# A change to a kernel

A Trainium2 kernel in Tile for eight cores. Each change is traced through the code before it is run; then its result is given, and at the end why.

## The inputs

From the reference program:

~~~python
kernel_name = 'mk_sandwich_d1_jaxref_r8_531cce'
~~~

The reference program's inputs, by name, type and shape, before any split over the cores:

~~~text
L0_attn_x: bfloat16 [4, 1024, 128]
L0_attn_wq: bfloat16 [128, 32]
L0_attn_bq: bfloat16 [32]
L0_attn_wqc: bfloat16 [32, 0]
L0_attn_bqc: bfloat16 [0]
L0_attn_wqr: bfloat16 [128, 128]
L0_attn_bqr: bfloat16 [128]
L0_attn_wkv: bfloat16 [128, 32]
L0_attn_bkv: bfloat16 [32]
L0_attn_wkr: bfloat16 [128, 128]
L0_attn_bkr: bfloat16 [128]
L0_attn_wkc: bfloat16 [32, 0]
L0_attn_bkc: bfloat16 [0]
L0_attn_wv: bfloat16 [32, 128]
L0_attn_bv: bfloat16 [128]
L0_attn_wo: bfloat16 [128, 128]
L0_attn_bo: bfloat16 [128]
L0_ffn_ln_scale: bfloat16 [128]
L0_ffn_ln_bias: bfloat16 [128]
L0_ffn_gate_w: bfloat16 [8, 128]
L0_ffn_Wg: bfloat16 [8, 128, 256]
L0_ffn_Wu: bfloat16 [8, 128, 256]
L0_ffn_Wd: bfloat16 [8, 256, 128]
L0_ffn_sWg: bfloat16 [128, 256]
L0_ffn_sWu: bfloat16 [128, 256]
L0_ffn_sWd: bfloat16 [256, 128]
~~~

## The kernel

This version passes the check below.

~~~python
import math
import numpy as np
import ml_dtypes
import concourse.bass as bass
import concourse.tile as tile
from concourse import mybir
F32 = mybir.dt.float32
BF16 = mybir.dt.bfloat16
ACT = mybir.ActivationFunctionType
ALU = mybir.AluOpType
NE = 8
SCALE = 1.0 / math.sqrt(8.0)
def input_shard_spec():
    return {"L0_attn_x": (("core_a", "core_b"), None, None)}
def _tables():
    inv = 1.0 / 10000.0 ** (np.arange(0, 128, 2, dtype=np.float32) / 128)
    ang = np.arange(1024, dtype=np.float32)[:, None] * inv[None, :]
    emb = np.concatenate([ang, ang], axis=-1)
    cos = np.cos(emb).T.astype(np.float32)
    sin = np.sin(emb).T.astype(np.float32)
    sin[:64] *= -1.0
    cs = np.stack([cos, sin], axis=1)
    own = cs.reshape(128, 2, 4, 128, 2)
    csk = cs.reshape(128, 2, 4, 256)
    csm = np.stack([np.concatenate([csk, own[..., h]], axis=3).transpose(0, 2, 1, 3)
                    for h in range(2)])
    i = np.arange(128)[:, None] % 64
    k = np.arange(128)[None, :]
    ml = np.stack([np.where((k - h + 1) // 2 - 1 == i, -30000.0, 0.0) for h in range(2)])
    mr = (i >= np.arange(64)[None, :]).astype(np.float32)
    dm = np.concatenate([ml, np.stack([mr, mr])], axis=2)
    bf = ml_dtypes.bfloat16
    return csm.astype(bf), dm.astype(bf)
def kernel(tc, ins, outs):
    nc = tc.nc
    out = outs[0]
    g = {k: ins["L0_" + k] for k in (
        "attn_x", "attn_wqr", "attn_bqr", "attn_wkv", "attn_bkv", "attn_wkr", "attn_bkr",
        "attn_wv", "attn_bv", "attn_wo", "attn_bo", "ffn_ln_scale", "ffn_ln_bias",
        "ffn_gate_w", "ffn_Wg", "ffn_Wu", "ffn_Wd", "ffn_sWg", "ffn_sWu", "ffn_sWd")}
    x = g["attn_x"]
    csm_np, dm_np = _tables()
    csm_d = nc.inline_tensor(csm_np, name="csm_tab")
    dm_d = nc.inline_tensor(dm_np, name="dm_tab")
    idb_d = nc.inline_tensor(np.eye(128).astype(ml_dtypes.bfloat16), name="idb_tab")
    idf_d = nc.inline_tensor(np.eye(128).astype(np.float32), name="idf_tab")
    pm = np.zeros((128, 8), np.float32)
    for p in range(128):
        pm[p, (p // 8) % 8] = 1.0
    pm_d = nc.inline_tensor(np.repeat(pm[:, :, None], 128, axis=2).astype(ml_dtypes.bfloat16), name="pm_tab")
    half = nc.sync.partition_id() % 2
    half_pe = nc.tensor.partition_id() % 2
    from contextlib import ExitStack
    with ExitStack() as es:
        cst = es.enter_context(tc.sbuf_pool(name="cst", bufs=1))
        wrk = es.enter_context(tc.sbuf_pool(name="wrk", bufs=2))
        hpool = es.enter_context(tc.sbuf_pool(name="hp", bufs=4))
        ppool = es.enter_context(tc.sbuf_pool(name="pp", bufs=8))
        big = es.enter_context(tc.psum_pool(name="big", bufs=2))
        accp = es.enter_context(tc.psum_pool(name="accp", bufs=1))
        gup = es.enter_context(tc.psum_pool(name="gup", bufs=2))
        sml = es.enter_context(tc.psum_pool(name="sml", bufs=1))
        def T(shape, dt, name):
            return cst.tile(shape, dt, name=name)
        xk = T([128, 8, 128], BF16, "xk")
        xr = x[0].rearrange("(j p) e -> p j e", p=128)
        idb = T([128, 128], BF16, "idb")
        wk = T([128, 192], BF16, "wk")
        wq = T([128, 192], BF16, "wq")
        csm = T([128, 4, 2, 384], BF16, "csm")
        brow = T([128, 4, 192], BF16, "brow")
        oneb = T([128, 256], BF16, "oneb")
        rowb = T([10, 128], BF16, "rowb")
        wkv = T([128, 128], BF16, "wkv")
        wv = T([128, 128], BF16, "wv")
        xo = T([128, 4, 128], BF16, "xo")
        dm = T([128, 192], BF16, "dm")
        pmk = T([128, 8, 128], BF16, "pmk")
        idf = T([128, 128], F32, "idf")
        wob = T([128, 128], BF16, "wob")
        bo1 = T([1, 128], BF16, "bo1")
        vz = T([128, 8, 4, 160], BF16, "vz")
        epsc = T([128, 1], F32, "epsc")
        dum = T([128, 1], F32, "dum")
        EN = mybir.EngineType
        ends = {}
        def later(inst, eng):
            tc.add_manual_dep(inst.ins, ends[eng].ins.name, NOSYNC, reason="after the head")
            return inst
        NOSYNC = mybir.DependencyInfo(mybir.DependencyClass.NoSync, mybir.DependencyReason.DATA)
        with tc.manual_schedule(engines={EN.DVE, EN.PE, EN.Activation, EN.Pool}):
            nc.vector.memset(epsc[:], 1e-5)
            nc.vector.memset(oneb[:], 1.0)
            nc.gpsimd.memset(brow[:].bitcast(F32), 0.0)
            nc.gpsimd.memset(wkv[:], 0.0)
            nc.gpsimd.memset(wv[:], 0.0)
            dps = sml.tile([128, 512], F32, name="dps", tag="sml")
            nc.tensor.matmul(dps[:, 0:128], lhsT=oneb[:, 0:128], rhs=oneb[:].rearrange("p (a w) -> p a w", a=2)[:, bass.ds(half_pe, 1), :], start=True, stop=True)
            for n in range(22):
                nc.tensor.matmul(dps[:, 0:256], lhsT=oneb[:, 0:128], rhs=oneb[:], start=True, stop=True)
            for j in range(8):
                nc.vector.memset(vz[:, j].bitcast(F32), 0.0)
            mhalf = T([128, 8], F32, "mhalf")
            nc.gpsimd.memset(mhalf[:], -0.5)
            nc.sync.dma_start(out=xk[:, 0:2, :], in_=xr[:, 0:2, :])
            nc.scalar.activation(dum[:], epsc[:], ACT.Gelu)
            nc.sync.dma_start(out=xk[:, 2:4, :], in_=xr[:, 2:4, :])
            nc.sync.dma_start(out=wk[:, 0:128], in_=g["attn_wkr"][:, :])
            nc.gpsimd.dma_start(out=brow[0:1, 0, 0:128], in_=g["attn_bkr"][:].unsqueeze(0))
            nc.gpsimd.dma_start(out=brow[0:1, 1, 0:128], in_=g["attn_bqr"][:].unsqueeze(0))
            nc.sync.dma_start(out=wq[:, 0:128], in_=g["attn_wqr"][:, :])
            nc.scalar.dma_start(out=xk[:, 4:8, :], in_=xr[:, 4:8, :])
            nc.scalar.dma_start(out=idb[:], in_=idb_d[:, :])
            nc.gpsimd.dma_start(out=brow[0:1, 2, 0:32], in_=g["attn_bkv"][:].unsqueeze(0))
            nc.gpsimd.dma_start(out=brow[0:1, 3, 0:128], in_=g["attn_bv"][:].unsqueeze(0))
            nc.sync.dma_start(out=csm[:, 0], in_=csm_d[bass.ds(half, 1), :, 0].squeeze(0))
            nc.scalar.dma_start(out=wkv[:, 0:32], in_=g["attn_wkv"][:, :])
            nc.sync.dma_start(out=csm[:, 1], in_=csm_d[bass.ds(half, 1), :, 1].squeeze(0))
            nc.sync.dma_start(out=wv[0:32, :], in_=g["attn_wv"][:, :])
            nc.sync.dma_start(out=pmk[:], in_=pm_d[:, :, :])
            nc.sync.dma_start(out=csm[:, 2:4], in_=csm_d[bass.ds(half, 1), :, 2:4].squeeze(0))
            nc.sync.dma_start(out=dm[:], in_=dm_d[bass.ds(half, 1), :, :].squeeze(0))
            nc.sync.dma_start(out=wob[:], in_=g["attn_wo"][:, :])
            nc.sync.dma_start(out=bo1[:], in_=g["attn_bo"][:].unsqueeze(0))
            nc.sync.dma_start(out=rowb[0:8, :], in_=g["ffn_gate_w"][:, :])
            nc.sync.dma_start(out=rowb[8:9, :], in_=g["ffn_ln_scale"][:].unsqueeze(0))
            nc.sync.dma_start(out=rowb[9:10, :], in_=g["ffn_ln_bias"][:].unsqueeze(0))
            nc.sync.dma_start(out=xo[:], in_=x[0].rearrange("(c p h) e -> h p c e", p=128, h=2)[bass.ds(half, 1)].squeeze(0))
            nc.sync.dma_start(out=idf[:], in_=idf_d[:, :])
            WG = T([128, 9, 256], BF16, "WG")
            WU = T([128, 9, 256], BF16, "WU")
            WD = T([128, 9, 2, 128], BF16, "WD")
            nc.sync.dma_start(out=WG[:, 8, :], in_=g["ffn_sWg"][:, :])
            nc.sync.dma_start(out=WU[:, 8, :], in_=g["ffn_sWu"][:, :])
            nc.sync.dma_start(out=WD[:, 8], in_=g["ffn_sWd"][:, :].rearrange("(i p) d -> p i d", p=128))
            nc.sync.dma_start(out=WG[:, 0:8, :], in_=g["ffn_Wg"].rearrange("n e i -> e n i"))
            nc.sync.dma_start(out=WU[:, 0:8, :], in_=g["ffn_Wu"].rearrange("n e i -> e n i"))
            for i in range(2):
                nc.sync.dma_start(out=WD[:, 0:8, i, :], in_=g["ffn_Wd"][:, 128 * i:128 * i + 128, :].rearrange("n p d -> p n d"))
            st = T([128, 8, 6], F32, "st")
            mv = T([128, 8, 2], F32, "mv")
            rs = T([128, 8], F32, "rs")
            sd = T([128, 8], F32, "sd")
            xn = T([128, 8, 128], BF16, "xn")
            xnT = T([128, 8, 128], BF16, "xnT")
            xnv = xnT[:].rearrange("p j (r h) -> p j h r", h=2)
            kq = T([128, 4, 384], BF16, "kq")
            qz = T([128, 8, 512], BF16, "qz")
            ckv = T([128, 1024], BF16, "ckv")
            gelus = []
            slow = [False]
            kqm = T([128, 3, 384], BF16, "kqm")
            kqx = T([128, 3], F32, "kqx")
            hb = T([128, 16], BF16, "hb")
            gflag = T([1, 1], mybir.dt.int32, "gflag")
            def bound():
                later(nc.vector.tensor_tensor(kqm[:, 0:2], kq[:, 0:2, :], kq[:, 2:4, :], ALU.max), "DVE")
                nc.vector.tensor_tensor(kqm[:, 2], kqm[:, 0], kqm[:, 1], ALU.max)
                nc.vector.reduce_max(kqx[:], kqm[:, 2].rearrange("p (n w) -> p n w", w=128), axis=mybir.AxisListType.X)
                later(nc.gpsimd.memset(hb[:], 0.0), "Pool")
                for i in range(2):
                    later(nc.gpsimd.tensor_copy(hb[64 * i:64 * i + 64, 8 * i:8 * i + 8], pmk[64 * i:64 * i + 64, :, 0]), "Pool")
                nc.vector.tensor_scalar(kqx[:], kqx[:], 1.0e15, 0.25, ALU.min, ALU.max)
                nc.gpsimd.tensor_tensor(yb[0][:, 128:130], kqx[:, 0:2], kqx[:, 2:3].to_broadcast([128, 2]), ALU.mult)
            def verdict():
                bd = sml.tile([16, 16], F32, name="bd", tag="sml")
                nc.tensor.matmul(bd[:], lhsT=hb[:], rhs=ev[0][:, :, 128:130], start=True, stop=True)
                over = wrk.tile([16, 16], F32, name="over")
                cnt = wrk.tile([16, 1], F32, name="cnt")
                nc.vector.tensor_scalar(over[:], bd[:], 60.0 * math.sqrt(8.0), None, ALU.is_gt)
                nc.vector.reduce_sum(cnt[:], over[:], axis=mybir.AxisListType.X)
                yield
                tot = sml.tile([1, 1], F32, name="tot", tag="sml")
                nc.tensor.matmul(tot[:], lhsT=cnt[:], rhs=ones[0:16, 0:1], start=True, stop=True)
                nc.vector.tensor_copy(gflag[:], tot[:])
                yield
            def st_stats(s):
                for j in (2 * s, 2 * s + 1):
                    nc.vector.bn_stats(st[:, j, :], xk[:, j, :])
                for j in (2 * s, 2 * s + 1):
                    nc.vector.bn_aggr(mv[:, j, :], st[:, j, :])
                sl = slice(2 * s, 2 * s + 2)
                nc.vector.tensor_scalar(sd[:, sl], mv[:, sl, 1], 1e-5, None, ALU.add)
                ends["Pool"] = nc.gpsimd.tensor_tensor(rs[:, sl], sd[:, sl], mhalf[:, 0:2], ALU.pow)
            tps = {}
            def st_norm(s):
                sl = slice(2 * s, 2 * s + 2)
                pool_, tag_ = ((gup, "gu"), (gup, "gu"), (accp, "acc"), (sml, "sml"))[s]
                tp = tps[s] = pool_.tile([128, 2, 128], BF16, name="tp", tag=tag_)
                for i in range(2):
                    j = 2 * s + i
                    nc.vector.tensor_scalar(xn[:, j, :], xk[:, j, :], mv[:, j, 0:1], rs[:, j:j + 1], ALU.subtract, ALU.mult)
                    nc.tensor.transpose(tp[:, i, :], xn[:, j, :], idb[:])
            Ms, bbs, vvs, ts = {}, {}, {}, {}
            def st_xnT(s):
                nc.scalar.copy(xnT[:, 2 * s:2 * s + 2, :], tps[s][:])
            def st_mm(s):
                bb = bbs[s] = gup.tile([128, 512], F32, name="bb", tag="gu")
                M = Ms[s] = big.tile([128, 2, 512], F32, name="M", tag="big")
                for i in (1, 0):
                    for (w_, n, c0, wd, rhs) in ((wk, 0, 0, 256, xnT[:, 2 * s:2 * s + 2, :]),
                                                 (wq, 1, 256, 128, xnv[:, 2 * s:2 * s + 2, bass.ds(half_pe, 1), :])):
                        o = bb[:, c0:c0 + wd] if i else M[:, 0, c0:c0 + wd]
                        nc.tensor.matmul(o, lhsT=w_[:, 64 * i:64 * i + 128], rhs=rhs, start=True, stop=False)
                        nc.tensor.matmul(o, lhsT=brow[:, n, 64 * i:64 * i + 128], rhs=oneb[:, 0:wd], start=False, stop=True)
                nc.tensor.matmul(M[:, 1, 0:256], lhsT=wkv[:], rhs=xnT[:, 2 * s:2 * s + 2, :], start=True, stop=False)
                nc.tensor.matmul(M[:, 1, 0:256], lhsT=brow[:, 2, 0:128], rhs=oneb[:], start=False, stop=True)
            def st_bt(s):
                bt = hpool.tile([128, 384], BF16, name="bt")
                t1 = hpool.tile([128, 384], BF16, name="t1")
                t2 = hpool.tile([128, 384], BF16, name="t2")
                ts[s] = t1, t2
                nc.scalar.copy(bt[:], bbs[s][:, 0:384])
                ts[s] += (bt,)
                if s < 3:
                    ends["Pool"] = nc.gpsimd.tensor_tensor(t2[:], bt[:], csm[:, s, 1, :], ALU.mult)
            def st_t1(s):
                nc.vector.tensor_tensor(ts[s][0][:], Ms[s][:, 0, 0:384], csm[:, s, 0, :], ALU.mult)
            def st_add(s):
                if s == 3:
                    nc.vector.tensor_tensor(ts[s][1][:], ts[s][2][:], csm[:, s, 1, :], ALU.mult)
                nc.vector.tensor_add(ts[s][0][:], ts[s][0][:], ts[s][1][:])
            def st_kq(s):
                gelus.append(nc.scalar.activation(kq[:, s, :], ts[s][0][:], ACT.Gelu))
            def st_ckv(s):
                gelus.append(nc.scalar.activation(ckv[:, 256 * s:256 * s + 256], Ms[s][:, 1, 0:256], ACT.Gelu))
            def st_qz(s):
                nc.vector.tensor_tensor(qz[:, :, 128 * s:128 * s + 128], kq[:, s, 256:384].unsqueeze(1).to_broadcast([128, 8, 128]), pmk[:], ALU.mult)
            def st_v(s):
                if s % 2 == 0:
                    pool_, tag_ = ((accp, "acc"), (sml, "sml"))[s // 2]
                    vvs[s] = pool_.tile([128, 2, 2, 128], F32, name="vv", tag=tag_)
                    vvs[s + 1] = vvs[s]
                for i in range(2):
                    j = 2 * s + i
                    ends["PE"] = nc.tensor.matmul(vvs[s][:, s % 2, i, :], lhsT=ckv[:, 128 * j:128 * j + 128], rhs=wv[:], start=True, stop=True)
            def st_vz(s):
                for i in range(2):
                    j = 2 * s + i
                    ends["DVE"] = nc.vector.tensor_copy(vz[:, j].rearrange("p r (m w) -> p r m w", w=40)[:, :, :, 0:8],
                                          vvs[s][:, s % 2, i, :].rearrange("p (r m d) -> p r m d", r=4, m=4))
            def fill(n, pool_=sml, tag_="sml"):
                d = pool_.tile([128, 512], F32, name="dps", tag=tag_)
                for _ in range(n):
                    nc.tensor.matmul(d[:, 0:256], lhsT=oneb[:, 0:128], rhs=oneb[:], start=True, stop=True)
            st_stats(0)
            nc.gpsimd.tensor_copy(wk[:, 128:192], wk[:, 0:64])
            nc.gpsimd.tensor_copy(brow[0:1, 0:2, 128:192], brow[0:1, 0:2, 0:64])
            st_stats(1)
            nc.gpsimd.tensor_copy(wq[:, 128:192], wq[:, 0:64])
            st_norm(0)
            st_xnT(0)
            fill(2)
            st_stats(2)
            st_norm(1)
            st_xnT(1)
            st_mm(0)
            st_stats(3)
            st_norm(2)
            st_bt(0)
            st_xnT(2)
            st_mm(1)
            st_norm(3)
            st_t1(0)
            st_bt(1)
            st_ckv(0)
            st_xnT(3)
            st_mm(2)
            st_t1(1)
            st_add(0)
            st_bt(2)
            st_kq(0)
            fill(4, accp, "acc")
            st_ckv(1)
            st_mm(3)
            st_t1(2)
            st_add(1)
            st_bt(3)
            st_kq(1)
            st_ckv(2)
            st_v(0)
            fill(4)
            st_t1(3)
            st_add(2)
            st_qz(0)
            st_kq(2)
            st_ckv(3)
            st_v(1)
            st_add(3)
            st_kq(3)
            st_v(2)
            st_v(3)
            fill(4, gup, "gu")
            st_vz(0)
            st_qz(1)
            st_vz(1)
            st_qz(2)
            st_qz(3)
            st_vz(2)
            st_vz(3)
        em = T([128, 4, 32], BF16, "em")
        ones = T([128, 128], F32, "ones")
        ebase = T([128, 16], F32, "ebase")
        gco = T([128, 8], F32, "gco")
        mr8 = T([128, 4, 8], F32, "mr8")
        later(nc.gpsimd.memset(em[:], 0.0), "Pool")
        for m in range(4):
            later(nc.gpsimd.memset(em[:, m, 8 * m:8 * m + 8], 1.0), "Pool")
        later(nc.gpsimd.memset(ones[:], 1.0), "Pool")
        later(nc.gpsimd.memset(ebase[:], math.e), "Pool")
        later(nc.gpsimd.memset(mr8[:], 3.0e38), "Pool")
        later(nc.gpsimd.memset(gco[:, 0:2], 1.0 + 1e-5), "Pool")
        later(nc.gpsimd.memset(gco[:, 2:8], 1e-5), "Pool")
        wst = T([128, 6], F32, "wst")
        wmv = T([128, 2], F32, "wmv")
        wo32 = T([128, 128], F32, "wo32")
        bo32 = T([1, 128], F32, "bo32")
        colb = T([128, 10], F32, "colb")
        gws = T([128, 8], F32, "gws")
        gwl = T([128, 8], F32, "gwl")
        gcb = T([128, 8], F32, "gcb")
        bst = T([1, 6], F32, "bst")
        bob = T([128, 128], F32, "bob")
        bmv = T([1, 2], F32, "bmv")
        bvc = T([128, 1], F32, "bvc")
        def consts():
            later(nc.vector.bn_stats(wst[:], wob[:]), "DVE")
            nc.vector.bn_aggr(wmv[:], wst[:])
            nc.vector.tensor_scalar(wo32[:], wob[:], wmv[:, 0:1], None, ALU.subtract)
            later(nc.vector.bn_stats(bst[:], bo1[:]), "DVE")
            nc.vector.bn_aggr(bmv[:], bst[:])
            nc.vector.tensor_scalar(bo32[:], bo1[:], bmv[:, 0:1], None, ALU.subtract)
            cb_ps = sml.tile([128, 10], BF16, name="cb_ps", tag="sml")
            pe(nc.tensor.transpose(cb_ps[:], rowb[:], idb[0:10, 0:10]))
            nc.vector.tensor_copy(colb[:], cb_ps[:])
            yield
            bc_ps = sml.tile([128, 1], F32, name="bc_ps", tag="sml")
            pe(nc.tensor.matmul(bc_ps[:], lhsT=brow[:, 3, 0:128], rhs=oneb[:, 0:1], start=True, stop=True))
            nc.vector.tensor_copy(bvc[:], bc_ps[:])
            yield
            bw_ps = sml.tile([1, 128], F32, name="bw_ps", tag="sml")
            pe(nc.tensor.matmul(bw_ps[:], lhsT=bvc[:], rhs=wo32[:], start=True, stop=True))
            nc.vector.tensor_add(bo32[:], bo32[:], bw_ps[:])
            yield
            bb_ps = sml.tile([128, 128], F32, name="bb_ps", tag="sml")
            pe(nc.tensor.matmul(bb_ps[:], lhsT=ones[0:1, :], rhs=bo32[:], start=True, stop=True))
            nc.vector.tensor_copy(bob[:], bb_ps[:])
            nc.vector.tensor_scalar(gws[:], colb[:, 0:8], colb[:, 8:9], None, ALU.mult)
            nc.vector.tensor_scalar(gwl[:], colb[:, 0:8], colb[:, 9:10], None, ALU.mult)
            gc_ps = sml.tile([128, 8], F32, name="gc_ps", tag="sml")
            yield
            pe(nc.tensor.matmul(gc_ps[:], lhsT=ones[:], rhs=gwl[:], start=True, stop=True))
            nc.vector.tensor_copy(gcb[:], gc_ps[:])
            yield
            bound()
        yb = [T([128, 130 if c == 0 else 128], BF16, f"yb{c}") for c in range(4)]
        ev = [T([128, 8, 130 if c == 0 else 128], BF16, f"ev{c}") for c in range(4)]
        ysl = T([128, 4, 128], BF16, "ysl")
        evs = T([128, 8, 512], BF16, "evs")
        ccs = ExitStack()
        es.callback(ccs.close)
        cc = ccs.enter_context(tc.collective(replica_groups=[list(range(8))], shared_outs=[e_[:] for e_ in ev], sems=4))
        ov = out.rearrange("b (c p h) e -> c p b h e", p=128, h=2)
        def share(c):
            inc = cc.remote_dma_broadcast_einops(ev[c][:], yb[c][:], remote_sem=cc.sems[c], repeat="R p f -> S p R f")
            cc.wait_inc(cc.sems[c], inc, acquire=[ev[c][:]])
            if c < 3:
                stores(c, ev[c][:, :, 0:128])
        def stores(c, src):
            sv = src.rearrange("p (b h) e -> p b h e", h=2)
            if c == 0 or slow[0] and c < 3:
                for h in range(2):
                    (nc.gpsimd if slow[0] else nc.sync).dma_start(out=ov[c, :, :, h], in_=sv[:, :, h])
            else:
                nc.sync.dma_start(out=ov[c], in_=sv)
        def groups_of(c):
            per_m = [[(m, j, 2 * c if j <= 2 * c else 2 * c + 1, 128 if j <= 2 * c else 64) for j in range(2 * c + 2)] for m in range(4)]
            if c == 0:
                gs = [per_m[0] + per_m[1], per_m[2] + per_m[3]]
            elif c == 1:
                gs = per_m
            elif c == 2:
                gs = []
                for h in range(2):
                    gs += [per_m[2 * h][0:4], per_m[2 * h + 1][0:4], per_m[2 * h][4:6] + per_m[2 * h + 1][4:6]]
            else:
                gs = []
                for m in range(4):
                    gs += [per_m[m][0:4], per_m[m][4:8]]
            res = []
            for gr in gs:
                o, lst = 0, []
                for (m, j, q0, w) in gr:
                    lst.append((m, j, q0, w, o))
                    o += w
                res.append((lst, o))
            return res
        def emit_scores(c, lst, W):
            Ps = []
            for rp in range(2):
                S = big.tile([128, 2, 512], F32, name="S", tag="big")
                P = ppool.tile([128, 2, 512], BF16, name="P")
                for (m, j, q0, w, off) in lst:
                    for i in range(2):
                        pe(nc.tensor.matmul(S[:, i, off:off + w],
                                            lhsT=kq[64 * i:64 * i + 64, j // 2, 128 * (j % 2):128 * (j % 2) + 128],
                                            rhs=qz[64 * i:64 * i + 64, 4 * rp + m, 64 * q0:64 * q0 + w], start=True, stop=(j < 2 * c),
                                            skip_group_check=True))
                    if j >= 2 * c:
                        for i in range(2):
                            pe(nc.tensor.matmul(S[:, i, off:off + 64], lhsT=dm[64 * i:64 * i + 64, 0:128], rhs=dm[64 * i:64 * i + 64, 128:192],
                                                start=False, stop=True, skip_group_check=True))
                exps.append(nc.scalar.activation(P[:, :, 0:W], S[:, :, 0:W], ACT.Exp, scale=SCALE))
                ei = exps[-1]
                if c == 0:
                    for gi_ in gelus:
                        tc.add_manual_dep(ei.ins, gi_.ins.name, mybir.DependencyInfo(mybir.DependencyClass.NoSync, mybir.DependencyReason.DATA),
                                          reason="table order")
                Ps.append(P)
                yield Ps
        accs, started = {}, {}
        last_pe = [None]
        exps = []
        pe_order = [True]
        def pe(inst):
            if pe_order[0]:
                if last_pe[0] is not None:
                    tc.add_manual_dep(inst.ins, last_pe[0].ins.name, NOSYNC, reason="PE order")
                last_pe[0] = inst
            return inst
        def emit_av(c, lst, Ps, last):
            if c not in accs:
                accs[c] = accp.tile([128, 2, 128], F32, name="acc", tag="acc")
                started[c] = [False] * 4
            acc = accs[c]
            for idx, (m, j, q0, w, off) in enumerate(lst):
                c0 = 64 * (q0 - 2 * c)
                for t in range(2):
                    for r in range(4):
                        lw = vz[:, j, r, 32 * m:32 * m + 32] if t == 0 else em[:, m, :]
                        pe(nc.tensor.matmul(acc[32 * r:32 * r + 32, t, c0:128], lhsT=lw, rhs=Ps[r % 2][:, r // 2, off:off + w],
                                            start=not started[c][r], stop=(last and idx == len(lst) - 1 and t == 1),
                                            skip_group_check=True))
                        started[c][r] = True
        def ln_stats(src, name, sqrt=False):
            s6 = wrk.tile([128, 6], F32, name=name + "s6")
            m2 = wrk.tile([128, 2], F32, name=name + "m2")
            v = wrk.tile([128, 1], F32, name=name + "v")
            r_ = wrk.tile([128, 1], F32, name=name + "r")
            nc.vector.bn_stats(s6[:], src)
            nc.vector.bn_aggr(m2[:], s6[:])
            if sqrt:
                nc.scalar.activation(v[:], m2[:, 1:2], ACT.Sqrt, bias=epsc[:])
                nc.vector.reciprocal(r_[:], v[:])
            else:
                nc.vector.tensor_scalar(v[:], m2[:, 1:2], 1e-5, None, ALU.add)
                nc.gpsimd.tensor_tensor(r_[:], v[:], mhalf[:, 0:1], ALU.pow)
            return m2, r_
        fs = {}
        work = []
        finals = []
        def front(c, src, f):
            m2, r_ = ln_stats(src, "a")
            yield
            x1 = f["x1"] = wrk.tile([128, 128], F32, name="x1")
            nc.vector.scalar_tensor_tensor(x1[:], in0=src, scalar=r_[:], in1=xo[:, c, :], op0=ALU.mult, op1=ALU.add)
            m1, r1 = ln_stats(x1[:], "b")
            yield
            xf = f["xf"] = wrk.tile([128, 128], F32, name="xf")
            (nc.gpsimd if c < 3 else nc.vector).tensor_scalar(xf[:], x1[:], m1[:, 0:1], r1[:], ALU.subtract, ALU.mult)
            rv = wrk.tile([128, 1], F32, name="rv")
            r2 = f["r2"] = wrk.tile([128, 1], F32, name="r2")
            nc.gpsimd.tensor_tensor(rv[:], r1[:], r1[:], ALU.mult)
            nc.gpsimd.tensor_tensor(rv[:], rv[:], m1[:, 1:2], ALU.mult)
            nc.gpsimd.tensor_scalar(rv[:], rv[:], 1.0, 1e-5, ALU.mult, ALU.add)
            nc.gpsimd.tensor_tensor(r2[:], rv[:], mhalf[:, 0:1], ALU.pow)
            yield
        def project(oT):
            a_ps = sml.tile([128, 128], F32, name="a_ps", tag="sml")
            pe(nc.tensor.matmul(a_ps[:], lhsT=oT[:], rhs=wo32[:], start=True, stop=True))
            a_sb = wrk.tile([128, 128], F32, name="a_sb")
            nc.vector.tensor_add(a_sb[:], a_ps[:], bob[:])
            return a_sb
        def logits(c, f):
            lt = f["lt"] = wrk.tile([128, 16], F32, name="lt")
            nc.vector.scalar_tensor_tensor(lt[:, 0:8], in0=f["lg_ps"][:], scalar=f["r2"][:], in1=gcb[:], op0=ALU.mult, op1=ALU.add)
            nc.vector.max(lt[:, 8:16], lt[:, 0:8])
        def select(c, f):
            nsel = wrk.tile([128, 8], F32, name="nsel")
            msel = f["msel"] = wrk.tile([128, 8], F32, name="msel")
            nc.vector.tensor_copy(mr8[:, c, 0:2], f["lt"][:, 8:10])
            nc.vector.match_replace(out=nsel[:], in_to_replace=mr8[:, c, :], in_values=f["lt"][:, 0:8], imm_value=3.0e38)
            nc.vector.tensor_scalar(msel[:], nsel[:], 3.0e38, None, ALU.is_equal)
        def weights(f, ex):
            w = wrk.tile([128, 8], F32, name="w")
            s2 = wrk.tile([128, 1], F32, name="s2")
            nc.vector.scalar_tensor_tensor(w[:], in0=ex[:, 8:16], scalar=1.0, in1=gco[:], op0=ALU.mult, op1=ALU.mult, accum_out=s2[:])
            nc.vector.reciprocal(s2[:], s2[:])
            nc.vector.scalar_tensor_tensor(w[:], in0=ex[:, 0:8], scalar=s2[:], in1=f["msel"][:], op0=ALU.mult, op1=ALU.mult)
            f["w"] = w
        def guarded():
            slow[0] = True
            del work[:], tq[:], hq[:], finals[:]
            neg = T([128, 256], F32, "neg")
            msk = T([128, 2, 128], mybir.dt.uint32, "msk")
            mps = gup.tile([128, 512], F32, name="mps", tag="gu")
            nc.vector.memset(neg[:], -1.0e37)
            nc.vector.memset(msk[0:64, 1, :], 1)
            nc.vector.memset(msk[64:128, 0, :], 0)
            for a in range(2):
                nc.tensor.matmul(mps[64 * a:64 * a + 64, 0:128], lhsT=dm[64 * a:64 * a + 64, 128:192], rhs=dm[64 * a:64 * a + 64, 0:128], start=True, stop=True)
                nc.vector.tensor_scalar(msk[64 * a:64 * a + 64, a, :], mps[64 * a:64 * a + 64, 0:128], -1.0, None, ALU.is_lt)
            for c in range(4):
                nk = 2 * c + 2
                op = sml.tile([128, 2, 128], F32, name="oa_s", tag="sml")
                for m in range(4):
                    for r in range(4):
                        i, m8 = r // 2, 4 * (r % 2) + m
                        S = big.tile([128, 1024], F32, name="S_s", tag="big")
                        for s in range(c + 1):
                            nc.tensor.matmul(S[:, 256 * s:256 * s + 256], lhsT=qz[64 * i:64 * i + 64, m8, 128 * c:128 * c + 128],
                                             rhs=kq[64 * i:64 * i + 64, s, 0:256], start=True, stop=True)
                        nc.vector.copy_predicated(S[:, 256 * c:256 * c + 256], msk[:].rearrange("p a k -> p (a k)"), neg[:])
                        mx = wrk.tile([128, 1], F32, name="mx_s")
                        nc.vector.reduce_max(mx[:], S[:, 0:128 * nk], axis=mybir.AxisListType.X)
                        nc.vector.tensor_scalar(mx[:], mx[:], -SCALE, None, ALU.mult)
                        Pq = wrk.tile([128, 1024], BF16, name="P_s")
                        nc.scalar.activation(Pq[:, 0:128 * nk], S[:, 0:128 * nk], ACT.Exp, scale=SCALE, bias=mx[:])
                        pt = gup.tile([128, 8, 128], BF16, name="pt_s", tag="gu")
                        for j in range(nk):
                            nc.tensor.transpose(pt[:, j, :], Pq[:, 128 * j:128 * j + 128], idb[:])
                        Pk = wrk.tile([128, 8, 128], BF16, name="Pk_s")
                        nc.scalar.copy(Pk[:, 0:nk], pt[:, 0:nk])
                        for t in range(2):
                            for j in range(nk):
                                lw = vz[:, j, r, 32 * m:32 * m + 32] if t == 0 else em[:, m, :]
                                nc.tensor.matmul(op[32 * r:32 * r + 32, t, :], lhsT=lw, rhs=Pk[:, j, :], start=(m == 0 and t == 0 and j == 0),
                                                 stop=(m == 3 and t == 1 and j == nk - 1), skip_group_check=True)
                oa = wrk.tile([128, 2, 128], F32, name="oa")
                nc.vector.tensor_copy(oa[:], op[:])
                for _ in chain(c, oa):
                    pass
                while work or tq or hq:
                    unit_experts()
                while finals:
                    step(finals)
            with tc.collective(replica_groups=[list(range(8))], shared_outs=[evs[:]], sems=1) as c2:
                inc = c2.remote_dma_broadcast_einops(evs[:], ysl[:].rearrange("p c e -> p (c e)"), remote_sem=c2.sems[0], repeat="R p f -> S p R f")
                c2.wait_inc(c2.sems[0], inc, acquire=[evs[:]])
            for c in range(3):
                stores(c, evs[:, :, 128 * c:128 * c + 128])
            nc.vector.tensor_copy(ev[3][:], evs[:, :, 384:512])
        def chain(c, oa):
            f = fs[c] = {}
            rden = wrk.tile([128, 128], F32, name="rden")
            oT = wrk.tile([128, 128], F32, name="oT")
            nc.vector.reciprocal(rden[:, 0:64], oa[:, 1, 0:64])
            yield
            yield
            nc.vector.reciprocal(rden[:, 64:128], oa[:, 1, 64:128])
            nc.gpsimd.tensor_mul(oT[:], oa[:, 0, :], rden[:])
            yield
            yield
            yield
            yield
            yield
            a_sb = project(oT)
            fr = front(c, a_sb[:], f)
            next(fr)
            yield
            yield
            next(fr)
            yield
            yield
            next(fr)
            yield
            yield
            yield
            yield
            yield
            yield
            xfp = sml.tile([128, 128], F32, name="xfp", tag="sml")
            pe(nc.tensor.transpose(xfp[:], f["xf"][:], idf[:]))
            xfT = wrk.tile([128, 128], F32, name="xfT")
            xfb = f["xfb"] = wrk.tile([128, 128], BF16, name="xfb")
            nc.vector.tensor_copy(xfT[:], xfp[:])
            nc.vector.tensor_copy(xfb[:], xfT[:])
            yield
            work.extend((c, e) for e in (8, 0, 1, 2, 3, 4, 5, 6, 7))
            f["fo"] = [wrk.tile([128, 128], F32, name=f"fo{n}") for n in range(2)]
            f["used"] = [False, False]
            yield
            lg_ps = f["lg_ps"] = sml.tile([128, 8], F32, name="lg_ps", tag="sml")
            pe(nc.tensor.matmul(lg_ps[:], lhsT=xfT[:], rhs=gws[:], start=True, stop=True))
            logits(c, f)
            nmx = wrk.tile([128, 1], F32, name="nmx")
            nc.vector.tensor_scalar(nmx[:], f["lt"][:, 8:9], -1.0, None, ALU.mult)
            select(c, f)
            yield
            ex = wrk.tile([128, 16], F32, name="ex")
            nc.scalar.activation(ex[:], f["lt"][:], ACT.Exp, bias=nmx[:])
            yield
            yield
            yield
            weights(f, ex)
            yield
        def add_y(f, n, e, y):
            fo, used = f["fo"][n], f["used"]
            if e == 8 and not pe_order[0]:
                nc.scalar.copy(fo[:], y)
            elif e == 8:
                nc.vector.tensor_copy(fo[:], y)
            elif not used[n] and not pe_order[0]:
                nc.scalar.activation(fo[:], y, ACT.Copy, scale=f["w"][:, e:e + 1])
            elif not used[n]:
                nc.vector.tensor_scalar(fo[:], y, f["w"][:, e:e + 1], None, ALU.mult)
            else:
                nc.vector.scalar_tensor_tensor(fo[:], in0=y, scalar=f["w"][:, e:e + 1], in1=fo[:], op0=ALU.mult, op1=ALU.add)
            used[n] = True
        def down(y, h_, e_, first=True, last=True):
            for i in range(2):
                pe(nc.tensor.matmul(y, lhsT=h_[:, 128 * i:128 * i + 128], rhs=WD[:, e_, i, :], start=(first and i == 0), stop=(last and i == 1)))
        def gate_up(o, c, e, xu=None):
            xb = fs[c]["xfb"][:]
            for k_, W_, x_ in ((0, WG, xb), (1, WU, xb if xu is None else xu)):
                for i in range(2):
                    pe(nc.tensor.matmul(o[:, 256 * k_ + 128 * i:256 * k_ + 128 * i + 128], lhsT=W_[:, e, 128 * i:128 * i + 128], rhs=x_,
                                        start=True, stop=True))
        def final(c):
            f = fs[c]
            fo = f["fo"][0]
            if f["used"][1]:
                nc.vector.tensor_add(fo[:], fo[:], f["fo"][1][:])
            m3, r3 = ln_stats(fo[:], "c", c == 3 and not slow[0])
            yield
            eng = nc.gpsimd if c < 3 else nc.vector
            eng.tensor_scalar(fo[:], fo[:], m3[:, 0:1], r3[:], ALU.subtract, ALU.mult)
            eng.tensor_add(ysl[:, c] if slow[0] else yb[c][:, 0:128], fo[:], f["x1"][:])
            if not slow[0]:
                share(c)
            yield
        tq, hq = [], []
        def unit_experts():
            new, y = None, None
            if work:
                c, e = work.pop(0)
                gu = gup.tile([128, 512], F32, name="gu", tag="gu")
                gate_up(gu, c, e)
                th = hpool.tile([128, 256], BF16, name="th")
                nc.scalar.activation(th[:], gu[:, 0:256], ACT.Tanh, scale=0.5)
                new = (c, e, gu, th)
            if hq:
                c2, e2, h2 = hq.pop(0)
                y = sml.tile([128, 128], F32, name="y1", tag="sml")
                down(y[:], h2, e2)
            if tq:
                product()
            if y is not None:
                add_y(fs[c2], 0, e2, y[:])
                if e2 == 7:
                    finals.append(final(c2))
            if new:
                tq.append(new)
        def product():
            c1, e1, gu1, th1 = tq.pop(0)
            h1 = hpool.tile([128, 256], BF16, name="h1")
            nc.vector.scalar_tensor_tensor(h1[:], in0=th1[:], scalar=1.0, in1=gu1[:, 0:256], op0=ALU.add, op1=ALU.mult)
            nc.vector.scalar_tensor_tensor(h1[:], in0=h1[:], scalar=0.5, in1=gu1[:, 256:512], op0=ALU.mult, op1=ALU.mult)
            hq.append((c1, e1, h1))
        def step(q):
            while q:
                try:
                    return next(q[0]) or 0
                except StopIteration:
                    q.pop(0)
            return 0
        sets = [(c, lst, W, gi == len(groups_of(c)) - 1) for c in range(4) for gi, (lst, W) in enumerate(groups_of(c))]
        cg = [consts()]
        avq = []
        cq = []
        def flush_av(u):
            if avq and (u is None or avq[0][0] <= u):
                _, c, lst, Ps, last = avq.pop(0)
                emit_av(c, lst, Ps, last)
                if last and c < 3:
                    oa = wrk.tile([128, 2, 128], F32, name="oa")
                    nc.vector.tensor_copy(oa[:], accs[c][:])
                    cq.append(chain(c, oa))
        EN = mybir.EngineType
        u = 0
        warmups = {1: 8, 2: 0, 3: 0}
        for (c, lst, W, lastg) in sets:
            for rp, Ps in enumerate(emit_scores(c, lst, W)):
                if u in warmups:
                    if u == 1:
                        wps = gup.tile([128, 512], F32, name="wps", tag="gu")
                    for _ in range(warmups[u]):
                        pe(nc.tensor.matmul(wps[:, 0:256], lhsT=oneb[:, 0:128], rhs=oneb[:], start=True, stop=True))
                flush_av(u)
                if u >= 3:
                    step(cg)
                step(cq)
                step(cq)
                unit_experts()
                step(finals)
                u += 1
            h = (len(lst) + 1) // 2
            avq.append((u + 1, c, lst[:h], Ps, False))
            avq.append((u + 2, c, lst[h:], Ps, lastg))
        while avq:
            flush_av(None)
        while cq:
            step(cq)
        pe_order[0] = False
        with tc.manual_schedule(engines={EN.DVE, EN.PE, EN.Activation, EN.Pool}):
            def tail_experts(c, items, slots, scaled=()):
                f = fs[c]
                pairs = [items[i:i + 2] for i in range(0, len(items), 2)]
                ys = []
                acc = None
                slots = list(slots)
                def new_y():
                    slots.append(slots.pop(0))
                    pool_, tag_ = slots[-1]
                    return pool_.tile([128, 2, 128], F32, name="y", tag=tag_)
                def load(pair):
                    gu = big.tile([128, 2, 512], F32, name="gu2", tag="big")
                    for _ in range(dummies[0]):
                        nc.tensor.matmul(gu[:, 0, :], lhsT=qz[:, 0, 0:128], rhs=qz[:, 1, :], start=True, stop=True)
                    for n, e in enumerate(pair):
                        gate_up(gu[:, n], c, e, f["xs"][:, scaled.index(e), :] if e in scaled else None)
                    th = hpool.tile([128, 2, 256], BF16, name="th2")
                    nc.scalar.activation(th[:, 0:len(pair)], gu[:, 0:len(pair), 0:256], ACT.Silu)
                    return pair, gu, th
                def sums():
                    for n, e, y in ys.pop(0):
                        add_y(f, n, e, y)
                nxt = load(pairs.pop(0)) if pairs else None
                yield
                mine = [h for h in hq if h[0] == c]
                if mine:
                    y = new_y()
                    for n, (_, e_, h_) in enumerate(mine):
                        down(y[:, n, :], h_, e_)
                    ys.append([(n, e_, y[:, n, :]) for n, (_, e_, h_) in enumerate(mine)])
                loaded = [nxt] if nxt else []
                if pairs:
                    loaded.append(load(pairs.pop(0)))
                while loaded:
                    pair, gu, th = loaded.pop(0)
                    n2 = len(pair)
                    h1 = hpool.tile([128, 2, 256], BF16, name="h2")
                    nc.vector.tensor_mul(h1[:, 0:n2], th[:, 0:n2], gu[:, 0:n2, 256:512])
                    plain = [(n, e) for n, e in enumerate(pair) if e not in scaled]
                    if plain:
                        y = new_y()
                    for n, e in plain:
                        down(y[:, n, :], h1[:, n], e)
                    for n, e in enumerate(pair):
                        if e in scaled:
                            if acc is None:
                                acc = new_y()
                            down(acc[:, 0, :], h1[:, n], e, e == scaled[0], e == scaled[-1])
                    while scaled and ys and "w" not in f:
                        yield True
                    early = bool(scaled and ys)
                    if early:
                        sums()
                    if pairs:
                        while set(scaled) & set(pairs[0]) and "xs" not in f:
                            yield True
                        loaded.append(load(pairs.pop(0)))
                    yield
                    while len(ys) == 1 and "w" not in f:
                        yield True
                    if ys and not early:
                        sums()
                        yield
                    if plain:
                        ys.append([(n, e, y[:, n, :]) for n, e in plain])
                while "w" not in f:
                    yield True
                while ys:
                    if len(ys) == 1 and len(ys[0]) == 1 and f["used"][1]:
                        nc.vector.tensor_add(f["fo"][0][:], f["fo"][0][:], f["fo"][1][:])
                        f["used"][1] = False
                    sums()
                if acc is not None:
                    nc.vector.tensor_add(f["fo"][0][:], f["fo"][0][:], f["fo"][1][:])
                    f["used"][1] = False
                    nc.vector.tensor_add(f["fo"][0][:], f["fo"][0][:], acc[:, 0, :])
                yield from final(c)
            def tail_chain(c, warm):
                f = fs[c] = {}
                rden = wrk.tile([128, 128], F32, name="rden")
                oT = wrk.tile([128, 128], F32, name="oT")
                oa = accs[c]
                nc.vector.reciprocal(rden[:, 0:64], oa[:, 1, 0:64])
                nc.vector.reciprocal(rden[:, 64:128], oa[:, 1, 64:128])
                nc.vector.tensor_mul(oT[:], oa[:, 0, :], rden[:])
                warm(3)
                a_ps = sml.tile([128, 128], F32, name="a_ps", tag="sml")
                nc.tensor.matmul(a_ps[:], lhsT=oT[:], rhs=wo32[:], start=True, stop=True)
                d = accp.tile([128, 512], F32, name="dps", tag="acc")
                keep.append(d)
                yield 1
                a_sb = wrk.tile([128, 128], F32, name="a_sb")
                nc.vector.tensor_add(a_sb[:], a_ps[:], bob[:])
                vd = verdict()
                for n, _ in enumerate(front(c, a_sb[:], f)):
                    if n < 2:
                        next(vd)
                        yield 2 if n == 0 else 1
                spin(8)
                xfp = sml.tile([128, 128], F32, name="xfp", tag="sml")
                nc.tensor.transpose(xfp[:], f["xf"][:], idf[:])
                spin(5)
                xfT = wrk.tile([128, 128], F32, name="xfT")
                xfb = f["xfb"] = wrk.tile([128, 128], BF16, name="xfb")
                nc.vector.tensor_copy(xfT[:], xfp[:])
                nc.scalar.copy(xfb[:], xfp[:])
                xft = wrk.tile([128, 128], BF16, name="xft")
                nc.scalar.copy(xft[:], f["xf"][:])
                f["fo"] = [wrk.tile([128, 128], F32, name=f"fo{n}") for n in range(2)]
                f["used"] = [False, False]
                lg_ps = f["lg_ps"] = sml.tile([128, 8], F32, name="lg_ps", tag="sml")
                nc.tensor.matmul(lg_ps[:], lhsT=xfT[:], rhs=gws[:], start=True, stop=True)
                last = tail_experts(c, [8, 0, 1, 2, 3, 4, 5, 6, 7], [(sml, "sml"), (gup, "gu")], up_scaled)
                next(last)
                yield 1
                eq.append(last)
                logits(c, f)
                ex = wrk.tile([128, 16], F32, name="ex")
                dl = wrk.tile([128, 8], F32, name="dl")
                nc.vector.tensor_scalar(dl[:], f["lt"][:, 0:8], f["lt"][:, 8:9], None, ALU.subtract)
                nc.gpsimd.tensor_tensor(ex[:, 0:8], ebase[:, 0:8], dl[:], ALU.pow)
                select(c, f)
                yield 2
                next(last)
                spin(3)
                nc.vector.max(ex[:, 8:16], ex[:, 0:8])
                weights(f, ex)
                dg = wrk.tile([128, len(up_scaled), 128], BF16, name="dg")
                xs = f["xs"] = wrk.tile([128, len(up_scaled), 128], BF16, name="xs")
                for n, e in enumerate(up_scaled):
                    if n < 2:
                        nc.scalar.activation(dg[:, n, :], idb[:], ACT.Copy, scale=f["w"][:, e:e + 1])
                    else:
                        nc.vector.tensor_scalar(dg[:, n, :], idb[:], f["w"][:, e:e + 1], None, ALU.mult)
                for n, e in enumerate(up_scaled):
                    nc.tensor.matmul(keep[0][:, 128 * n:128 * n + 128], lhsT=xft[:], rhs=dg[:, n, :], start=True, stop=True)
                nc.scalar.copy(xs[:].rearrange("p n t -> p (n t)"), keep[0][:, 0:128 * len(up_scaled)])
                next(last)
                next(last)
                yield 0
            keep = []
            up_scaled = (4, 5, 6, 7)
            def spin(n):
                for _ in range(2 * n):
                    nc.tensor.matmul(keep[0][:, 0:128], lhsT=oneb[:, 0:128], rhs=oneb[:, 0:128], start=True, stop=True)
            def warm(n):
                d = gup.tile([128, 512], F32, name="dps", tag="gu")
                for _ in range(n):
                    nc.tensor.matmul(d[:, 0:512], lhsT=qz[:, 0, 0:128], rhs=qz[:, 1, :], start=True, stop=True)
            left = [e for (c_, e) in work]
            while tq:
                product()
            dummies = [0]
            eq = finals + [tail_experts(2, left, [(gup, "gu"), (gup, "gu")])]
            def piece():
                for gen in list(eq):
                    try:
                        if not next(gen):
                            return gen
                    except StopIteration:
                        eq.remove(gen)
                return None
            next(eq[-1])
            for n in tail_chain(3, warm):
                for _ in range(n):
                    piece()
            dummies[0] = 0
            while eq:
                piece()
        ccs.close()
        fl = nc.values_load(gflag[0:1, 0:1], min_val=0, max_val=256, skip_runtime_bounds_check_because="a count of 256 comparisons")
        with tc.If(fl > 0, preferred_fallthrough_block=False):
            guarded()
        stores(3, ev[3][:])
~~~

## The check

Each version is built for the chip and then run in the instruction-level simulator with its race detector on. The run must end, and the outputs must be finite and agree with the reference within bounds. A version can fail by a data race, a semaphore race, a deadlock, NaN or inf, wrong values, a read of memory that it has not written, or a refusal by the build. The simulator fills memory that was never written with NaN and refuses most reads of bytes that still belong to an earlier tile. Tile gives a tile its slot at its first write; tiles of one tag take their slots in the order in which the code first writes them, while other ready work may be reordered; a deadlock over slots is found when the kernel is built.

## Change 1, to the kernel above

~~~diff
--- before.py
+++ after.py
@@ -761,9 +761,9 @@
                             if acc is None:
                                 acc = new_y()
                             down(acc[:, 0, :], h1[:, n], e, e == scaled[0], e == scaled[-1])
-                    while scaled and ys and "w" not in f:
+                    while c == 3 and ys and "w" not in f:
                         yield True
-                    early = bool(scaled and ys)
+                    early = c == 3 and bool(ys)
                     if early:
                         sums()
                     if pairs:
@@ -866,7 +866,7 @@
             while tq:
                 product()
             dummies = [0]
-            eq = finals + [tail_experts(2, left, [(gup, "gu"), (gup, "gu")])]
+            eq = finals + [tail_experts(2, left, [(gup, "gu"), (gup, "gu")], up_scaled)]
             def piece():
                 for gen in list(eq):
                     try:
@@ -875,10 +875,24 @@
                     except StopIteration:
                         eq.remove(gen)
                 return None
-            next(eq[-1])
+            f2 = fs[2]
+            xft2 = wrk.tile([128, 128], BF16, name="xft")
+            dg2 = wrk.tile([128, 4, 128], BF16, name="dg")
+            nc.gpsimd.tensor_copy(xft2[:], f2["xf"][:])
+            nc.gpsimd.tensor_tensor(dg2[:], idb[:].unsqueeze(1).to_broadcast([128, 4, 128]),
+                                    f2["w"][:, 4:8].unsqueeze(2).to_broadcast([128, 4, 128]), ALU.mult)
+            c2gen = eq[-1]
+            next(c2gen)
             for n in tail_chain(3, warm):
                 for _ in range(n):
                     piece()
+                if "xs" not in f2:
+                    xs2 = f2["xs"] = wrk.tile([128, 4, 128], BF16, name="xs")
+                    st2 = keep[0]
+                    for n_ in range(4):
+                        nc.tensor.matmul(st2[:, 128 * n_:128 * n_ + 128], lhsT=xft2[:], rhs=dg2[:, n_, :], start=True, stop=True)
+                    nc.scalar.copy(xs2[:].rearrange("p n t -> p (n t)"), st2[:])
+                    next(c2gen)
             dummies[0] = 0
             while eq:
                 piece()
~~~

### Trace

1. The diff, hunk by hunk.
- `tail_experts`, two lines: the wait for `"w"` and `early` are keyed on `c == 3` instead of on `scaled`.
- `eq`: the chunk-2 generator now gets `up_scaled` = (4,5,6,7), so its experts 4 to 7 use `f["xs"]` and the shared PSUM tile `acc` (tag "gu").
- Before the tail: `xft2` (tag "xft") and `dg2` (tag "dg") are written on Pool from `xf`, `idb` and `w` of chunk 2.
- In the tail loop: `xs2` (tag "xs") is made through four matmuls into `keep[0]` (tag "acc") and an ACT copy. One extra `next(c2gen)` follows.

2. First hunk. For c=3 `scaled` was already non-empty, so both conditions keep their value. For c=2 they were false before and stay false. Nothing moves.

3. Does `f2["w"]` exist at that point, and does `left` contain 4 to 7 starting at 4? `acc` gets `start` only where `e == scaled[0]`. The sets are 2, 4, 6 and 8 groups, two units each: units 0-3, 4-11, 12-23, 24-39. The last AV halves of chunks 0, 1 and 2 flush at u=6, 14 and 26. Each unit steps `cq` twice, and a chain has 24 yields, with `work.extend` in call 19.
- Chain 0: calls 1,2 at u=6, call 24 at u=17.
- Chain 1 waits behind it: call 1 at u=18, call 19 at u=27, call 24 at u=29.
- Chain 2: call 1 at u=30, call 19 at u=39.

Chunk 1's work drains over u=27..35, so at u=39 only (2,8) is popped. Then `while cq: step(cq)` runs calls 21 to 24, which includes `weights`. Hence `left` = [0..7], `w` is present, and `while tq: product()` puts (2,8) in `hq`. The pairs are (0,1),(2,3),(4,5),(6,7); no pair mixes plain and scaled. Chunk 1's `final` ran at u=37 and 38, and `eq[-1]` is the chunk-2 generator.

4. New Pool operands. `xft2` casts fp32 SBUF to bf16. `dg2` multiplies `idb` repeated over dim 1 by `w[:,4:8]` repeated along the last dim; all three are [128,4,128] in SBUF. The Trainium skill bars Pool from PSUM, and none is used. Each Q7 core reads its own partitions, and the tracked producers are `xf` (Pool), `w` (DVE) and the `nc.scalar.dma_start` that loads `idb`. `xf` and `w` have two slots; chunk 3's versions take chunk 1's slots, so chunk 2's bytes survive. "xft", "dg" and "xs" already had two slots each at the same size: one use for chunk 2, one for chunk 3. SBUF does not grow.

5. Is `keep[0]` defined, and is its bank free? `tail_chain` runs `keep.append(d)` before its first `yield 1`, and the insertion comes after that yield. Tag "acc" has one slot, held by `accs[3]`; its last reader is `nc.vector.tensor_mul(oT[:], oa[:, 0, :], rden[:])`, issued earlier. The four matmuls each write 128 fp32 columns with start and stop, filling all 512 columns of one bank, and the copy reads exactly those. `spin(8)` later overwrites columns 0-127; that write-after-read is on a tracked tile, so the PE waits for the ACT copy. Closed.

6. Generator trace for chunk 2, with big, gup and DVE order.
- Initial `next`: load (0,1), big#1.
- First `piece`: y8 in gup, load (2,3) in big#2, product of (0,1), y01 in the slot that `warm` leaves. Then `set(scaled) & {4,5}` is non-empty with no "xs": `yield True`; `piece` returns None.
- Insertion: `xs2` written, then `next(c2gen)` loads (4,5) into big#3, whose previous tile (0,1) has its Silu and DVE product already issued.
- `yield 2`: sums of y8; then product (2,3), y23 into y8's slot, load (6,7) into big#4.
- `yield 1`: sums of y01.

So the extra `next` replaces only the load that formerly sat in the first piece, and the phase is unchanged.

7. Can big lock up? Next comes `next(last)`, loading chunk 3's (8,0) into big#5, the slot of (4,5), whose DVE product is not yet issued. The PE waits there. The product is issued in the following piece; on DVE it sits ahead of `logits`, and it needs only `gu45` and Silu45, both earlier on PE and ACT. DVE work before it (`xfT`) needs only the earlier transpose. No cycle.

8. Can `acc` lock up gup? `acc` first writes in that same piece, taking y01's slot, whose two readers were issued in the preceding piece. Experts 4 and 5 accumulate (start at e=4,i=0). Next pieces: sums of y23; then product (6,7) and downs 6, 7 with stop. Chunk 3's (8,0) y goes to sml; its y for (1,2) needs gup and finds y23's slot already read. Chunk 3's own `acc` comes only after chunk 2's generator has ended, by when `nc.vector.tensor_add(..., acc[:, 0, :])` is issued. At most two gup tiles live at once.

9. Does another `start` disturb the open group between experts 5 and 6? The Trainium skill states in PSUM — Partial Sum Buffer that `first_mm` clears its whole bank on the quadrants written. Only e=4 writes `acc` with start, tiles are padded to a bank, and other matmuls between lie in other banks. The sum survives.

10. Values. The matmul gives out[feat,tok] = xft[tok,feat]·w[tok], the layout of `xfb`. Up is linear, so scaling its input scales the expert; unselected tokens carry w=0. `fo[0]` collects 8,0,2 and `fo[1]` collects 1,3; both are added, then `acc`, once each. `used[1]` is cleared so `final` adds nothing twice. The bf16 roundings match those of chunk 3. `y` is not read when `plain` is empty.

11. Weighing. No fault remains. The riskiest new access is the early use of the single "acc" slot through `keep[0]`, closed by the `oT` multiply having been issued before it; next is the long-lived gup `acc`, closed by y23's sums preceding chunk 3's gup tile. The forecast is that the version passes, with residual doubt about mixed dtypes on Pool and numerical margin.

Verdict before the run: it passes the check (chance of passing: 84 in 100).

### Result

The version passed the check.

## Why change 1 passed

A near version deadlocked:

~~~text
concourse.bass_interp.DeadlockException: Deadlock detected!
Tile st2_2230 (needed by I-2231, InstMatmult from kernel.py::893) is waiting for a slot of tag 'gu' of pool 'gup' (bufs=2); all of that tag's slots are held by y_2208, y_2224.
If the tiles on a line above must be live at the same time, raise bufs= for their tag or give some of them another tag.
Core 0, ins I-2232, InstMatmult from kernel.py::893 deadlocked waiting for instruction I-2231, InstMatmult from kernel.py::893 to start in instruction I-2232
Core 0, ins I-2233, InstMatmult from kernel.py::893 deadlocked waiting for instruction I-2232, InstMatmult from kernel.py::893 to start in instruction I-2233
[cut]
~~~

From that version to this one:

~~~diff
--- before.py
+++ after.py
@@ -889,5 +889,5 @@
                 if "xs" not in f2:
                     xs2 = f2["xs"] = wrk.tile([128, 4, 128], BF16, name="xs")
-                    st2 = gup.tile([128, 512], F32, name="st2", tag="gu")
+                    st2 = keep[0]
                     for n_ in range(4):
                         nc.tensor.matmul(st2[:, 128 * n_:128 * n_ + 128], lhsT=xft2[:], rhs=dg2[:, n_, :], start=True, stop=True)
~~~

The change could most easily have broken over the PSUM slot for the scaled inputs of chunk 2. The line that keeps it right is `st2 = keep[0]`. That tile has tag "acc", whose one slot was held by `accs[3]`. Its last reader, `nc.vector.tensor_mul(oT[:], oa[:, 0, :], rden[:])`, is issued before the new matmuls and needs nothing from them.

The near version wrote `st2` into a fresh "gu" tile instead. At that point both "gu" slots hold `y` tiles; `y_2208` and `y_2224` are likely expert 8's tile and the pair (0,1)'s. Their readers come from `sums()` in pieces that run after the insertion. With `pe_order[0]` false, `add_y` copies expert 8 with `nc.scalar.copy(fo[:], y)` and first uses `fo[1]` through `nc.scalar.activation`, both on ACT.

ACT is in the manual schedule, and `nc.scalar.copy(xs2[:]..., st2[:])` stands ahead of those reads. So `st2` waits for a slot, the slots wait for reads on ACT, and ACT waits for `st2`. The message names the tag and both holders; the ACT leg comes from the code and is likely. The deciding rule is the message's: a tile waits until its tag has a free slot.

On a chip. No chip run of this version is shown, and a pass in the simulator leaves that open.

The trace in hindsight. The forecast was right. Step 5 decided it, with the "acc" slot's last reader issued before the insertion; step 6 lists the "gu" holders at that moment, y8 and y01. Recounted: 24 yields in `chain`, `left` equal to 0 to 7, and the "gu" order `warm`, y8, y01, y23, `acc` over two slots. The result settles, in the simulator only, the doubts of step 11 about mixed dtypes on Pool and the numerical margin. The trace did not set out that the new ACT copy stands ahead of the ACT reads of y8 and y01, which is what a "gu" tile would have met.

To carry over. When a change inserts a PSUM tile into a manually scheduled stretch, list which tiles hold its tag there and, if they hold all of that tag's slots, check that at least one holder's last reader is issued before the new tile's users on the same engine and needs nothing from them or from work issued behind them.
